# Convolutional attention, spectral autocorrelation attention and a two-choice mixture-of-experts layer

A Trainium2 kernel in raw Bass, and a series of changes to it. Each change is traced through the code, then its result is given.

The kernel is written as one instruction stream per engine, ordered by explicit semaphore waits over hand-placed SBUF views and the eight PSUM banks of `ps`. After the two attention stages, tokens are routed to eight experts and processed in 39 tiles: GpSimd gathers rows, TensorE multiplies, ScalarE applies Gelu, VectorE evacuates PSUM, and GpSimd scatters the results to DRAM. SyncE waits for every scatter, then loads the two expert rows of each token into `ygot`. VectorE adds six of the eight token pairs into `tt`, while ScalarE and GpSimd handle the two in `POOL_PAIRS`. TensorE turns the pairs in `TURN_ORDER`, ScalarE copies each turn into `outT`, and SyncE stores it.

## The inputs

The reference program's inputs, by name, type and shape:

~~~text
x: float32 [2, 256, 32, 32]
L0_conv_norm_w: float32 [256]
L0_conv_norm_b: float32 [256]
L0_conv_wq: float32 [256, 256]
L0_conv_bq: float32 [256]
L0_conv_wk: float32 [256, 256]
L0_conv_bk: float32 [256]
L0_conv_wv: float32 [256, 256]
L0_conv_bv: float32 [256]
L0_conv_wp: float32 [256, 256]
L0_conv_bp: float32 [256]
L1_attn_Wq: float32 [256, 256]
L1_attn_bq: float32 [256]
L1_attn_Wk: float32 [256, 256]
L1_attn_bk: float32 [256]
L1_attn_Wv: float32 [256, 256]
L1_attn_bv: float32 [256]
L1_attn_Wo: float32 [256, 256]
L1_attn_bo: float32 [256]
L1_ffn_Wg: float32 [256, 8]
L1_ffn_bg: float32 [8]
L1_ffn_W1: float32 [8, 256, 384]
L1_ffn_b1: float32 [8, 384]
L1_ffn_W2: float32 [8, 384, 256]
L1_ffn_b2: float32 [8, 256]
~~~

## The kernel

This version passes the check below. Parts that the changes do not touch are left out, as marked.

~~~python
from contextlib import ExitStack
import numpy as np
import concourse.bass as bass
from concourse import mybir
ALU = mybir.AluOpType
ACT = mybir.ActivationFunctionType
AX_X = mybir.AxisListType.X
F32 = mybir.dt.float32
F16 = mybir.dt.float16
U32 = mybir.dt.uint32
P = 128
B = 2
C = 256
CC = C // P
N = 1024
NT = N // P
HALF = N // 2
QUARTER = N // 4
HEADS = 8
DK = C // HEADS
TOPK = int(2 * np.log(N))
GROUP = C // 32
E = 8
H = 384
HC = H // P
T = B * N
TT = T // P
TILES = 2 * TT + E - 1
EPS_CONV = 1e-6
EPS_TOK = 1e-5
ATT_SCALE = 1.0 / 16
SPEC_SCALE = 1.0 / 32
ODD, EVEN = 4 * HALF, 2 * QUARTER
TAB = ODD + 2 * EVEN
def split16(a):
    hi = a.astype(np.float16)
    return hi, (a - hi.astype(np.float64)).astype(np.float16)
def dft_constants():
# ... lines 39 to 53 left out
    def forward(parts, length):
        m = np.concatenate(parts, 0).T
        return m.reshape(length // P, P, -1).transpose(1, 0, 2).reshape(P, -1)
    def inverse(parts):
        return np.stack(parts, 1).reshape(P, -1)
# ... lines 59 to 63 left out
    consts = np.concatenate([
        np.eye(P), (p[:, None] // GROUP == p[None, :] // GROUP) / float(GROUP),
        pair_mask, np.tile(np.arange(E), (P, 1)),
# ... lines 67 to 72 left out
    route[:, 2 * TILES + TT:] = np.tile(np.arange(TT) > 0, E)
    token = P * np.arange(TT)[None, :] + p[:, None]
    const16 = np.concatenate([np.eye(P), p[:, None] < p[None, :], np.ones((P, P)), np.tile(p, (P, 1)), token, token], 1)
# ... lines 76 to 81 left out
def conv_attn_moe_kernel(nc, g, out, debug=None):
    with ExitStack() as ctx:
        def sb(name, shape, dt=F32):
            return ctx.enter_context(nc.sbuf_tensor(name, shape, dt))
        def sem(name):
            return ctx.enter_context(nc.semaphore(name))
        def view(region, at_kb, dims, dt):
            size = int(np.prod(dims)) * (2 if dt == F32 else 1)
            flat = region[:, int(at_kb * 512):int(at_kb * 512) + size]
            if dt == F32:
                flat = flat.bitcast(F32)
            names = "abc"[:len(dims)]
            return flat.rearrange(f"p ({' '.join(names)}) -> p {' '.join(names)}", **dict(zip(names[1:], dims[1:]))) \
                if len(dims) > 1 else flat
        ps = ctx.enter_context(nc.psum_tensor("ps", [P, 8, 512], F32))
# ... lines 97 to 109 left out
        def odd(tab, k):
            return tab[:, 512 * k:512 * (k + 1)]
        def even(tab, which, k):
            o = ODD + which * EVEN + QUARTER * k
            return tab[:, o:o + QUARTER]
        late = sb("late", [P, 12 * 1024], F16)
        wraw = view(late, 0, [8, CC * C], F32)
        def raw(which, chunk):
            return wraw[:, which, chunk * C:(chunk + 1) * C]
        WQ, WK, WV, WP = range(4)
        prep = sb("prep", [P, 3 * 1024 + 256], F16)
        wpT = view(prep, 0, [CC, C], F32)
        A = [view(prep, 2 + i, [CC, C], F16) for i in range(2)]
        UW = [view(prep, 4 + 1.25 * i, [CC, C + 1], F16) for i in range(2)]
# ... lines 124 to 128 left out
        NW, NB, BQ, BK, BV = range(5)
# ... lines 130 to 175 left out
        Y = [view(late, 8 + 4 * i, [NT, C], F16) for i in range(2)]
# ... lines 177 to 180 left out
        RING, FIRST = [], {}
        SPLIT = 3
        def ring(name, n, taker, high=0):
            FIRST.setdefault(name, len(RING))
            RING.extend([(taker, high, name)] * n)
# ... lines 186 to 206 left out
        def bank_of(f):
            if f < len(RING0):
                return RING0[f]
            return RING1[f % 2] if f < PHASE2 else RING2[(f - PHASE2) % 8]
        def bank(f):
            return ps[:, bank_of(f), :]
        def taken_count(f):
            return sum(t == RING[f][0] for t, _, _ in RING[:f + 1])
        def high_count(f):
            return sum(hi for _, hi, _ in RING[:f + 1])
        filled, v_taken, a_taken, high_made = sem("filled"), sem("v_taken"), sem("a_taken"), sem("high_made")
        sums_full, sums_taken = sem("sums_full"), sem("sums_taken")
        def fills(name):
            return [f for f, (_, _, n) in enumerate(RING) if n == name]
        def wait_taken(eng, f):
            eng.wait_ge(v_taken if RING[f][0] == "V" else a_taken, taken_count(f))
        s_full, s_exp = sem("s_full"), sem("s_exp")
        x_in = [sem(f"x_in{q}") for q in range(B * CC)]
# ... lines 225 to 240 left out
        ACTV = nc.scalar.activation
        V, PL, PE = nc.vector, nc.gpsimd, nc.tensor
        xrows = nc.dram_tensor("token_rows_dram", (T, 2 * C), F16).ap()
        yrows = nc.dram_tensor("expert_rows_dram", (2 * T + TILES * P, C), F32).ap()
# ... lines 245 to 266 left out
        oh32 = view(work, 4, [2, TT * E], F32)
        slot = view(work, 5, [3, 2 * TT], F32)
        slot_u = view(work, 5.5, [3, 2 * TT], F32).bitcast(U32)
        onehot_p = view(tiles, 8, [2 * TT, P], F16)
        onehot_t = view(tiles, 0, [2 * TT, 2 * TILES], F16)
        pf = view(work, 6, [5, TILES], F32)
        idx = sb("idx", [P, 2, TILES], U32)
        wcmp = view(work, 7, [TILES * E + TILES + TILES], F16)
        gx = view(late, 0, [6, 2 * C], F16)
        hf = view(late, 6, [3, HC * P], F32)
        hh = [view(late, 10.5 + 2.25 * i, [3, HC * P], F16) for i in range(2)]
        xT = view(late, 15, [2, 4 * P], F16)
        ysb = view(late, 17, [4, C], F32)
        psx = [ps[:, 0, :], ps[:, 1, :]]
        psh = [ps[:, 2, 0:HC * P], ps[:, 3, 0:HC * P]]
        psy = [ps[:, 4, 0:C], ps[:, 5, 0:C]]
        ygot = view(l0, 0, [2, TT, C], F32)
        outT = view(l0, 32, [B * CC, N], F32)
        tt = t1[:, :, :, :].rearrange("p b j c -> p (b j) c")
        ffn_in, b1_in, b2_in = sem("ffn_in"), sem("b1_in"), sem("b2_in")
        stage_in = [sem("stage_in0"), sem("stage_in1")]
        we_high, we_low = sem("we_high"), sem("we_low")
        row_high, row_low, row_out = sem("row_high"), sem("row_low"), sem("row_out")
        gate_ready, gexp_ready, choice_ready, perm_part, idx_ready, where_ready = (
            sem(n) for n in ("gate_ready", "gexp_ready", "choice_ready", "perm_part", "idx_ready", "where_ready"))
        gates_ready, weighed, pool_added, pool_combined = sem("gates_ready"), sem("weighed"), sem("pool_added"), sem("pool_combined")
        POOL_PAIRS, TURN_ORDER = (1, 4), (0, 2, 1, 3, 5, 4, 6, 7)
        hot_ready, hot_weighed = sem("hot_ready"), sem("hot_weighed")
        gathered = [sem(f"gathered{k}") for k in range(6)]
        scattered = [sem(f"scattered{k}") for k in range(4)]
        x_turned, x_taken, hid_full, gelu_done, hid_high, hid_low, y_full, y_taken = (
            sem(n) for n in ("x_turned", "x_taken", "hid_full", "gelu_done", "hid_high", "hid_low", "y_full", "y_taken"))
        y_in = [sem(f"y_in{k}") for k in range(8)]
        combined, out_turned, out_taken = sem("combined"), sem("out_turned"), sem("out_taken")
        block = ctx.enter_context(nc.Block())
        @block.sync
        def _(sp):
            for b in range(B):
                for k in range(CC):
                    sp.dma_start(x_sb[b][:, k, :], g["x"][b].rearrange("(k p) a b -> k p (a b)", p=P)[k]).then_inc(x_in[b * CC + k], 16)
                if b == 0:
                    sp.dma_start(const[:, :], g["const_f32"]).then_inc(const_in, 16)
                    for n, name in enumerate(["L0_conv_norm_w", "L0_conv_norm_b", "L0_conv_bq", "L0_conv_bk", "L0_conv_bv"]):
                        sp.dma_start(cols[:, n, :], g[name].rearrange("(k p) -> p k", p=P), allow_slow_non_contiguous=True).then_inc(small_in, 16)
            for i, name in enumerate(["fwd_hi", "fwd_lo"]):
                sp.dma_start(fwd[i][:, :], g[name]).then_inc(fwd_in, 16)
            for i, name in enumerate(["inv_hi", "inv_lo"]):
                sp.dma_start(inv[i][:, :], g[name]).then_inc(inv_in, 16)
            sp.wait_ge(sums_full, B * NT)
            sp.dma_start(inv32, g["inv_f32"]).then_inc(inv32_in, 16)
            sp.dma_start(wg_sb[:, :, :], g["L1_ffn_Wg"].rearrange("(k p) e -> p k e", p=P)).then_inc(ffn_in, 16)
            for e in range(E):
                sp.dma_start(b1_sb[:, E - 1 - e, :], g["L1_ffn_b1"][e].rearrange("(k p) -> p k", p=P), allow_slow_non_contiguous=True).then_inc(b1_in, 16)
            def stage_load(n):
                if n == 0:
                    sp.wait_ge(filled, FIRST[f"U{B * NT - 1}"] + 1)
                if n >= 2:
                    sp.wait_ge(we_low, n - 1)
                w = g["L1_ffn_W2" if n % 2 else "L1_ffn_W1"][n // 2].rearrange("(k p) h -> p k h", p=P)
                sp.dma_start(stage[n % 2].rearrange("p (k h) -> p k h", k=HC if n % 2 else CC), w).then_inc(stage_in[n % 2], 16)
            for n in range(2):
                stage_load(n)
            sp.wait_ge(sums_full, B * NT)
            sp.wait_ge(u_ready, B * NT)
            sp.dma_start(const16, g["const_f16"]).then_inc(ffn_in, 16)
            sp.dma_start(route_f32, g["route_f32"]).then_inc(ffn_in, 16)
            for n in range(2, 8):
                stage_load(n)
            sp.wait_ge(spec_ready, B)
            for e in range(E):
                sp.dma_start(b2_all[:, E - 1 - e, :], g["L1_ffn_b2"][e].partition_broadcast(P)).then_inc(b2_in, 16)
            for b in range(B):
                for n in range(8, 14) if b == 0 else range(14, 16):
                    stage_load(n)
                sp.wait_ge(row_low, b + 1)
                sp.dma_start(xrows[b * N:(b + 1) * N, :].rearrange("(j p) c -> p j c", p=P), yn16[b]).then_inc(row_out, 16)
            for k in range(4):
                sp.wait_ge(scattered[k], 16 * len(range(k, TILES, 4)))
            for q in range(8):
                for c in range(2):
                    sp.dma_start(ygot[:, c, 2 * q:2 * q + 2, :],
                                 yrows[c * T + 2 * q * P:c * T + 2 * (q + 1) * P, :].rearrange("(j p) c -> p j c", p=P)).then_inc(y_in[q], 16)
            for b in range(B):
                for half in range(2):
                    sp.wait_ge(out_taken, 1 + max(TURN_ORDER.index(4 * b + 2 * half + i) for i in range(2)))
                    sp.dma_start(out[b].rearrange("(k p) a b -> p k (a b)", p=P)[:, :, half * HALF:(half + 1) * HALF],
                                 outT[:, b * CC:(b + 1) * CC, half * HALF:(half + 1) * HALF]).then_inc(out_sem, 16)
            sp.wait_ge(out_sem, 16 * 2 * B)
        @block.gpsimd
        def _(pool):
            PL.memset(half_neg[:, :], -0.5).then_inc(consts_made, 1)
            PL.memset(mean_of_all[:, :], 1.0 / C).then_inc(consts_made, 1)
            pool.dma_start(bp_all[:, :], g["L0_conv_bp"].partition_broadcast(P)).then_inc(late_in, 16)
            pool.dma_start(bo_all[:, :], g["L1_attn_bo"].partition_broadcast(P)).then_inc(late_in, 16)
            pool.dma_start(bg_all[:, :], g["L1_ffn_bg"].partition_broadcast(P)).then_inc(late_in, 16)
            for n, name in enumerate(["bq", "bk", "bv"]):
                pool.dma_start(qkv_row[:, n * C:(n + 1) * C], g[f"L1_attn_{name}"].rearrange("(a n) -> a n", a=1)).then_inc(late_in, 16)
            pool.wait_ge(consts_made, 2)
            def group_root(b):
                wait_taken(pool, fills(f"gn{b}")[1])
                PL.tensor_tensor(gn[:, 3, b * CC:(b + 1) * CC], gn[:, 5, b * CC:(b + 1) * CC], half_neg[:, 0:CC], ALU.pow).then_inc(root_ready, 1)
            group_root(0)
            def rstd(n):
                pool.wait_ge(var_ready, n + 1)
                PL.tensor_tensor(trs[:, 1, :], trs[:, 0, :], half_neg[:, :], ALU.pow).then_inc(rstd_ready, 1)
            for n in range(B * NT):
# ... lines 373 to 382 left out
                if n == 8:
                    rstd(0)
            def expert_low(n):
                pool.wait_ge(we_high, n + 1)
                o = (n % 2) * 2 * CC * H
                PL.tensor_tensor(experts[:, E - 1 - n // 2, o + CC * H:o + 2 * CC * H], stage[n % 2],
                                 experts[:, E - 1 - n // 2, o:o + CC * H], ALU.subtract).then_inc(we_low, 1)
            def rows_low(b):
                pool.wait_ge(row_high, b + 1)
                PL.tensor_tensor(yn16[b][:, :, C:2 * C], yn, yn16[b][:, :, 0:C], ALU.subtract).then_inc(row_low, 1)
            def cross_products(b):
                wait_taken(pool, fills(f"Q{b}")[-1])
                for n, (qi, ki) in enumerate([(1, 0), (0, 1)]):
                    PL.tensor_tensor(prod_pool[b][n], qk[:, qi::2, 0:C], qk[:, ki::2, C:2 * C], ALU.mult).then_inc(crossed, 1)
            def weigh_imaginary(b):
                pool.wait_ge(wh_ready, b + 1)
                vi = val[b][:, 1::2, :].rearrange("p a (h d) -> p a h d", d=DK)
                for n, row in enumerate((4, 3)):
                    w = wh[:, row, :].rearrange("p (a h) -> p a h", h=HEADS).unsqueeze(3).to_broadcast([P, 4, HEADS, DK])
                    PL.tensor_tensor(prod_pool[b][n].rearrange("p a (h d) -> p a h d", d=DK), vi, w, ALU.mult).then_inc(vi_weighed, 1)
            def context_low(b):
                pool.wait_ge(cx_high, CC * b + 1)
                PL.tensor_tensor(cx[1][:, 0, :], cx32[:, 0, :], cx[0][:, 0, :], ALU.subtract).then_inc(cx_low0, 1)
            def residual_bias(b):
                pool.wait_ge(xf32_ready, 2 * b + 2)
                PL.tensor_tensor(t1[:, b, :, :], t1[:, b, :, :], bo_all[:, :].unsqueeze(1).to_broadcast([P, NT, C]), ALU.add).then_inc(t_bo, 1)
            rstd(1)
            cross_products(0)
            residual_bias(0)
            residual_bias(1)
            weigh_imaginary(0)
            cross_products(1)
            for n in range(4):
                expert_low(n)
            context_low(0)
            for n in range(4, 8):
                expert_low(n)
            weigh_imaginary(1)
            for n in range(8, 10):
                expert_low(n)
            rstd(2)
            for n in range(10, 12):
                expert_low(n)
            context_low(1)
            rows_low(0)
            for n in range(12, 14):
                expert_low(n)
            rstd(3)
            rows_low(1)
            pool.wait_ge(hot_ready, 1)
            hot = onehot_t[:, :, TILES:]
            PL.tensor_tensor(onehot_t[:, :, 0:TILES], hot, token_id.unsqueeze(2).to_broadcast([P, 2 * TT, TILES]), ALU.mult).then_inc(hot_weighed, 1)
            pool.wait_ge(hot_weighed, 1)
            PL.tensor_tensor(hot[:, TT:, :], hot[:, TT:, :], hot[:, TT:, :], ALU.add).then_inc(hot_weighed, 1)
            for n in range(14, 2 * E):
                expert_low(n)
            pool.wait_ge(row_out, 16 * B)
            pool.wait_ge(idx_ready, 1)
            for i in range(TILES + 7):
                if i == 7:
                    pool.wait_ge(idx_ready, 2)
# ... lines 444 to 448 left out
                if s >= 0:
                    pool.wait_ge(y_taken, s + 1)
                    pool.indirect_dma_start(yrows, bass.IndirectOffsetOnAxis(idx[:, 1, s:s + 1], 0), ysb[:, s % 4, :], None).then_inc(scattered[s % 4], 16)
            for n, q in enumerate(POOL_PAIRS):
                pool.wait_ge(weighed, n + 1)
                js = slice(2 * q, 2 * q + 2)
                PL.tensor_tensor(ygot[:, 0, js, :], ygot[:, 0, js, :], ygot[:, 1, js, :], ALU.add).then_inc(pool_added, 1)
                pool.wait_ge(pool_added, n + 1)
                PL.tensor_tensor(tt[:, js, :], tt[:, js, :], ygot[:, 0, js, :], ALU.add).then_inc(pool_combined, 1)
        @block.scalar
        def _(act):
# ... lines 460 to 462 left out
            for n, name in enumerate(["Wq", "Wk", "Wv", "Wo"]):
                act.dma_start(wraw[:, 4 + n, :].rearrange("p (k c) -> p k c", k=CC),
                              g[f"L1_attn_{name}"].rearrange("(k p) c -> p k c", p=P)).then_inc(aw_in, 16)
            def make_high(f, dst, src, **kw):
                act.wait_ge(filled, f + 1)
                ACTV(dst, src, ACT.Identity, **kw).then_inc(high_made, 1)
            def take(f, dst, src, **kw):
                act.wait_ge(filled, f + 1)
                ACTV(dst, src, ACT.Identity, **kw).then_inc(a_taken, 1)
            def attn_weight_high(w):
                f = FIRST[f"attnW{w}"]
                dst = woW[0][:, :, :] if w == 3 else qkvW[0][:, :, w * C:(w + 1) * C]
                make_high(f, dst, bank(f).rearrange("p (k c) -> p k c", k=CC))
            def normalise(b):
                act.wait_ge(affine_ready, b + 1)
                if b:
                    act.wait_ge(h0_low, CC)
                for k in range(CC):
                    q = b * CC + k
                    ACTV(h32[:, k, :], x_sb[b][:, k, :], ACT.Identity, bias=gn[:, 7, q:q + 1],
                         scale=gn[:, 6, q:q + 1]).then_inc(h32_ready, 1)
            def z_high(b, m):
                wait_taken(act, FIRST["small"])
                for half in range(2):
                    f = FIRST[f"G{b}_{m}"] + half
                    make_high(f, z[b][0][:, m, half * 512:(half + 1) * 512], bank(f), bias=gq[:, m:m + 1])
            def x_high(b, m):
                for k in range(2):
                    f = FIRST[f"D{b}_{m}"] + k
                    make_high(f, xhat[0][:, m, k * 512:(k + 1) * 512], bank(f))
            def xf_hi(b):
                for i, part in enumerate((slice(0, 4), slice(4, 8))):
                    act.wait_ge(xf32_ready, 2 * b + i + 1)
                    ACTV(xf[0][:, part, :], xf32[b][:, part, :], ACT.Identity).then_inc(xf_high, 1)
            def take_qkv(b, chunks=range(NT)):
                for k in range(2 * chunks[0], 2 * chunks[-1] + 2):
                    f = fills(f"Q{b}")[k]
                    if k == 0 and b:
                        act.wait_ge(spec_ready, b)
                    dst = qk[:, k // 2, :] if k % 2 == 0 else val[b][:, k // 2, :]
                    take(f, dst, bank(f)[:, 0:512 if k % 2 == 0 else 256])
            def delays(b):
                act.wait_ge(peak_ready, b + 1)
                ACTV(dspace[b][2][0:HEADS, :], dspace[b][0][0:HEADS, :], ACT.Exp, bias=top[:, 16:17], scale=1.0 / (N * DK)).then_inc(exp_ready, 1)
            def y_hi(b):
                for i in range(2):
                    act.wait_ge(y_ready, 2 * b + i + 1)
                    ACTV(Y[0][:, i::2, :], Y32[:, i::2, :], ACT.Identity).then_inc(y_high, 1)
            def cx_hi(b):
                for m in range(CC):
                    wait_taken(act, FIRST[f"I{b}"] + 2 * m + 1)
                    ACTV(cx[0][:, m, :], cx32[:, m, :], ACT.Identity).then_inc(cx_high, 1)
            def expert_high(n):
                act.wait_ge(stage_in[n % 2], 16 * (n // 2 + 1))
                if n == 0:
                    act.wait_ge(sums_full, B * NT)
                if n == 4:
# ... lines 520 to 524 left out
                o = (n % 2) * 2 * CC * H
                ACTV(experts[:, E - 1 - n // 2, o:o + CC * H], stage[n % 2], ACT.Identity).then_inc(we_high, 1)
            def rows_high(b):
                act.wait_ge(shift_ready, b + 1)
                if b:
                    act.wait_ge(row_low, 1)
                for j in range(NT):
                    last = ACTV(yn[:, j, :], t1[:, b, j, :], ACT.Identity, bias=trs[:, 2, j:j + 1], scale=trs[:, 1, j:j + 1])
                last.then_inc(yn_ready, 1)
                act.wait_ge(yn_ready, b + 1)
                ACTV(yn16[b][:, :, 0:C], yn, ACT.Identity).then_inc(row_high, 1)
            def turned_tokens(b, parts=range(4)):
                for k in parts:
                    f = fills(f"YT{b}")[k]
                    take(f, tT[b][:, :, k * 2 * P:(k + 1) * 2 * P], bank(f).rearrange("p (k t) -> p k t", k=CC))
            normalise(0)
            f = FIRST["A"]
            make_high(f, A[0].rearrange("p k c -> p (k c)"), bank(f), scale=ATT_SCALE)
            z_high(0, 0)
            z_high(0, 1)
            f = FIRST["UW"]
            make_high(f, UW[0][:, :, 0:C], bank(f).rearrange("p (k c) -> p k c", k=CC))
            for n in range(B * NT):
# ... lines 548 to 552 left out
                if n >= 2:
                    act.wait_ge(p_low, n - 1)
                ACTV(prob[:, n % 2, :], psS, ACT.Exp, bias=sm[:, 2, n:n + 1], accum_out=sm[:, 3, n:n + 1]).then_inc(s_exp, 1)
                act.wait_ge(s_exp, n + 1)
                if n >= 2:
                    act.wait_ge(sums_full, n - 1)
                ACTV(Pt[0][:, n % 2, :], prob[:, n % 2, :], ACT.Identity).then_inc(p_high, 1)
                if n == 2:
                    normalise(1)
                if n in (3, 4):
                    act.wait_ge(h32_ready, CC + n - 2)
                    ACTV(h[1][0][:, n - 3, :], h32[:, n - 3, :], ACT.Identity).then_inc(h1_high, 1)
                if 1 <= n <= 4:
                    attn_weight_high(n - 1)
# ... lines 567 to 599 left out
            act.wait_ge(gate_ready, 1)
            ACTV(gt[:, 1, :], gt[:, 0, :], ACT.Exp).then_inc(gexp_ready, 1)
            act.wait_ge(b1_in, 16 * E)
            act.wait_ge(where_ready, 1)
            for s in range(TILES):
                e = act.value_load(where[0:1, s:s + 1], min_val=0, max_val=E - 1)
                act.wait_ge(hid_full, s + 1)
                if s >= 3:
                    act.wait_ge(hid_low, s - 2)
                for m in range(HC):
                    last = ACTV(hf[:, s % 3, m * P:(m + 1) * P], psh[s % 2][:, m * P:(m + 1) * P], ACT.Gelu,
                                bias=b1_sb[:, bass.ds(e, 1), m])
                last.then_inc(gelu_done, 1)
                act.wait_ge(gelu_done, s + 1)
                if s >= 3:
                    act.wait_ge(y_full, s - 2)
                ACTV(hh[0][:, s % 3, :], hf[:, s % 3, :], ACT.Identity).then_inc(hid_high, 1)
            def weigh(q):
                act.wait_ge(y_in[q], 32)
                for c in range(2):
                    for j in (2 * q, 2 * q + 1):
                        last = ACTV(ygot[:, c, j, :], ygot[:, c, j, :], ACT.Identity, scale=gt[:, 2 + c, j:j + 1])
                last.then_inc(weighed, 1)
            act.wait_ge(gates_ready, 1)
            weigh(POOL_PAIRS[0])
            for n, q in enumerate(TURN_ORDER):
                if n == 3:
                    weigh(POOL_PAIRS[1])
                act.wait_ge(out_turned, n + 1)
                ACTV(outT[:, (q // 4) * CC:(q // 4 + 1) * CC, (q % 4) * 2 * P:(q % 4 + 1) * 2 * P],
                     ps[:, 6 + n % 2, :].rearrange("p (k t) -> p k t", k=CC), ACT.Identity).then_inc(out_taken, 1)
        @block.vector
        def _(dve):
            steps = [0]
            def step(ins):
                steps[0] += 1
                ins.then_inc(v_step, 1)
                dve.wait_ge(v_step, steps[0])
            def full(f):
                dve.wait_ge(filled, f + 1)
            def low(f, dst, src, hi, scalar=1.0, op0=ALU.mult):
                full(f)
                dve.wait_ge(high_made, high_count(f))
                V.scalar_tensor_tensor(out=dst, in0=src, scalar=scalar, in1=hi, op0=op0, op1=ALU.subtract).then_inc(v_taken, 1)
# ... lines 644 to 654 left out
            def group_mean(b):
                q = slice(b * CC, (b + 1) * CC)
                f = fills(f"gn{b}")[0]
                full(f)
# ... lines 659 to 663 left out
            def group_affine(b):
                q = slice(b * CC, (b + 1) * CC)
                f = fills(f"gn{b}")[1]
                full(f)
# ... lines 668 to 696 left out
            def attn_weight_low(w):
                f = FIRST[f"attnW{w}"]
                dst = [woW[i][:, :, :] if w == 3 else qkvW[i][:, :, w * C:(w + 1) * C] for i in range(2)]
                low(f, dst[1], bank(f).rearrange("p (k c) -> p k c", k=CC), dst[0])
            def z_low(b, m):
                for half in range(2):
                    f = FIRST[f"G{b}_{m}"] + half
                    s = slice(half * 512, (half + 1) * 512)
                    low(f, z[b][1][:, m, s], bank(f), z[b][0][:, m, s], scalar=gq[:, m:m + 1], op0=ALU.add)
            def score_max(n):
                wait_taken(dve, FIRST[f"U{n}"])
                dve.wait_ge(s_full, n + 1)
                r = uT[:, n % 2, C:C + 1]
                step(V.reduce_max(sm[:, 0, n:n + 1], psS, AX_X))
                step(V.tensor_tensor(sm[:, 1, n:n + 1], sm[:, 0, n:n + 1], r, ALU.add))
                V.tensor_tensor(sm[:, 2, n:n + 1], r, sm[:, 1, n:n + 1], ALU.subtract).then_inc(bias_ready, 1)
# ... lines 713 to 720 left out
            def take_tokens(b):
                dve.wait_ge(sums_full, NT * (b + 1))
                for j in range(0, NT, 2):
                    V.tensor_tensor(t1[:, b, j:j + 2, :], psV[:, j:j + 2, :],
                                    bp_all[:, :].unsqueeze(1).to_broadcast([P, 2, C]), ALU.add).then_inc(sums_taken, 1)
                dve.wait_ge(sums_taken, (NT // 2) * (b + 1))
# ... lines 727 to 734 left out
            def token_norm(b):
                dve.wait_ge(rstd_ready, b + 1)
                for j in range(NT):
                    last = V.tensor_scalar(xn[:, j, :], t1[:, b, j, :], tmv[:, j, 0:1], trs[:, 1, j:j + 1],
                                           ALU.subtract, ALU.mult)
                step(last)
            def token_shift(b):
                dve.wait_ge(rstd_ready, B + b + 1)
                V.scalar_tensor_tensor(out=trs[:, 2, :], in0=tmv[:, :, 0], scalar=-1.0, in1=trs[:, 1, :],
                                       op0=ALU.mult, op1=ALU.mult).then_inc(shift_ready, 1)
            def fold_tokens(b):
                x32 = xf32[b]
                V.tensor_tensor(x32[:, 0:4, :], xn[:, 0:4, :], xn[:, 4:8, :], ALU.subtract)
                V.tensor_tensor(fold[b], xn[:, 0:4, :], xn[:, 4:8, :], ALU.add).then_inc(xf32_ready, 1)
                dve.wait_ge(xf32_ready, 2 * b + 1)
                V.tensor_tensor(x32[:, 4:6, :], fold[b][:, 0:2, :], fold[b][:, 2:4, :], ALU.subtract)
                V.tensor_tensor(x32[:, 6:8, :], fold[b][:, 0:2, :], fold[b][:, 2:4, :], ALU.add).then_inc(xf32_ready, 1)
            def xf_low(b):
                for i, part in enumerate((slice(0, 4), slice(4, 8))):
                    dve.wait_ge(xf_high, 2 * b + i + 1)
                    V.tensor_tensor(xf[1][:, part, :], xf32[b][:, part, :], xf[0][:, part, :], ALU.subtract).then_inc(xf_ready, 1)
            def x_low(b, m):
                for k in range(2):
                    f = FIRST[f"D{b}_{m}"] + k
                    s = slice(k * 512, (k + 1) * 512)
                    low(f, xhat[1][:, m, s], bank(f), xhat[0][:, m, s])
# ... lines 761 to 777 left out
            def delays(b):
                hs = slice(0, HEADS)
                corr, left, weight = (t[hs, :] for t in dspace[b][0:3])
                fe, fo = FIRST[f"C{b}"], FIRST[f"C{b}"] + 1
                ev, ep = even32[b][hs, 0:2, :], even32[b][hs, 2:4, :]
                full(fe)
                step(V.tensor_copy(ev[:, 0, :], bank(fe)[hs, QUARTER:512]))
                V.tensor_tensor(ep[:, 0, :], ev[:, 0, :], bank(fe)[hs, 0:QUARTER], ALU.add)
                V.tensor_tensor(ep[:, 1, :], ev[:, 0, :], bank(fe)[hs, 0:QUARTER], ALU.subtract).then_inc(v_taken, 1)
                wait_taken(dve, fe)
                full(fo)
                V.tensor_tensor(corr[:, 0:HALF], ep.rearrange("p a b -> p (a b)"), bank(fo)[hs, :], ALU.add)
                V.tensor_tensor(corr[:, HALF:N], ep.rearrange("p a b -> p (a b)"), bank(fo)[hs, :], ALU.subtract).then_inc(v_taken, 1)
                wait_taken(dve, fo)
                step(V.max(top[:, 0:8], corr))
                V.tensor_scalar(top[:, 16:17], top[:, 0:1], -1.0 / (N * DK), None, ALU.mult).then_inc(peak_ready, 1)
                step(V.match_replace(left, top[:, 0:8], corr, -3.0e38))
                step(V.max(top[:, 8:16], left))
                dve.wait_ge(exp_ready, b + 1)
                step(V.scalar_tensor_tensor(out=left, in0=corr, scalar=top[:, TOPK - 1:TOPK], in1=weight, op0=ALU.is_ge, op1=ALU.mult,
                                            accum_out=top[:, 17:18]))
                step(V.reciprocal(top[:, 18:19], top[:, 17:18]))
                V.tensor_scalar(by_sum[:, :], ident[hs, hs], top[:, 18:19], None, ALU.mult).then_inc(weight_ready, 1)
            def w_fold(b):
                f = FIRST[f"T{b}"]
# ... lines 803 to 811 left out
                step(V.tensor_copy(wT[0][:, :], fd))
                V.tensor_tensor(wT[1][:, :], fd, wT[0][:, :], ALU.subtract).then_inc(v_taken, 1)
            def apply_delays(b):
                f = FIRST[f"W{b}"]
# ... lines 816 to 825 left out
                def wide(ap):
                    return ap.unsqueeze(3).to_broadcast([P, 4, HEADS, DK])
                def heads(ap):
                    return ap.rearrange("p a (h d) -> p a h d", d=DK)
# ... lines 830 to 842 left out
            def inverse(b):
                for m in range(CC):
# ... lines 845 to 849 left out
                    V.tensor_tensor(ehalf[b][:, m, QUARTER:HALF], e0, bank(fe)[:, 0:QUARTER], ALU.add)
                    V.tensor_tensor(ehalf[b][:, m, HALF:HALF + QUARTER], e0, bank(fe)[:, 0:QUARTER], ALU.subtract).then_inc(v_taken, 1)
                    wait_taken(dve, fe)
                    full(fo)
                    ee = ehalf[b][:, m, QUARTER:HALF + QUARTER]
                    V.tensor_tensor(cx32[:, m, 0:HALF], ee, bank(fo), ALU.add)
                    V.tensor_tensor(cx32[:, m, HALF:N], ee, bank(fo), ALU.subtract).then_inc(v_taken, 1)
                dve.wait_ge(cx_high, CC * (b + 1))
                V.tensor_tensor(cx[1][:, 1, :], cx32[:, 1, :], cx[0][:, 1, :], ALU.subtract).then_inc(cx_low1, 1)
# ... lines 859 to 866 left out
            def gate_take(b):
                for half, f in enumerate(fills(f"gate{b}")):
                    full(f)
                    js = slice(b * NT + half * NT // 2, b * NT + (half + 1) * NT // 2)
                    V.tensor_tensor(sc[:, js, :], bank(f)[:, 0:NT // 2 * E].rearrange("p (j e) -> p j e", e=E),
                                    trs[:, 1, half * NT // 2:(half + 1) * NT // 2].unsqueeze(2).to_broadcast([P, NT // 2, E]), ALU.mult).then_inc(v_taken, 1)
                    wait_taken(dve, f)
            def gate_order(b):
# ... lines 875 to 882 left out
            def by_tile(ap):
                return ap.rearrange("p (j e) -> p j e", e=E)
            def by_expert(ap):
                return ap.rearrange("p (e j) -> p e j", e=E)
# ... lines 887 to 946 left out
            def take_gathered(s):
                dve.wait_ge(x_turned, s + 1)
                if s >= 2:
                    dve.wait_ge(hid_full, s - 1)
                V.tensor_copy(xT[:, s % 2, :], psx[s % 2]).then_inc(x_taken, 1)
            def hidden_low(s):
                dve.wait_ge(hid_high, s + 1)
                if s >= 3:
                    dve.wait_ge(y_full, s - 2)
                V.tensor_tensor(hh[1][:, s % 3, :], hf[:, s % 3, :], hh[0][:, s % 3, :], ALU.subtract).then_inc(hid_low, 1)
            def take_result(s):
                e = dve.value_load(where[0:1, s:s + 1], min_val=0, max_val=E - 1)
                dve.wait_ge(y_full, s + 1)
                if s >= 4:
                    dve.wait_ge(scattered[s % 4], 16 * (s // 4))
                V.tensor_tensor(ysb[:, s % 4, :], psy[s % 2], b2_all[:, bass.ds(e, 1), :].rearrange("p a c -> p (a c)"), ALU.add).then_inc(y_taken, 1)
            def combine():
                for q in range(8):
                    if q in POOL_PAIRS:
                        continue
                    dve.wait_ge(y_in[q], 32)
                    for c in range(2):
                        for j in (2 * q, 2 * q + 1):
                            last = V.scalar_tensor_tensor(out=tt[:, j, :], in0=ygot[:, c, j, :], scalar=gt[:, 2 + c, j:j + 1],
                                                          in1=tt[:, j, :], op0=ALU.mult, op1=ALU.add)
                        if c == 0:
                            step(last)
                    last.then_inc(combined, 1)
            z_low(0, 0)
            z_low(0, 1)
            f = FIRST["UW"]
            low(f, UW[1][:, :, 0:C], bank(f).rearrange("p (k c) -> p k c", k=CC), UW[0][:, :, 0:C])
            for n in range(B * NT + 1):
                if n >= 1:
                    weigh_values(n - 1)
                if n < B * NT:
                    score_max(n)
                if n == 0:
                    channel_stats(1)
                if n == 1:
                    group_mean(1)
# ... lines 988 to 1048 left out
        def _(pe):
# ... lines 1050 to 1078 left out
            def hl(pair, *ix):
                return tuple(t[ix] for t in pair)
            S = slice(None)
            def group_means(b):
                pe.wait_ge(mean_ready, b + 1)
                PE.matmul(fill(f"gn{b}")[:, 0:CC], blockdiag, mv[:, b * CC:(b + 1) * CC, 0], start=True, stop=True).then_inc(filled, 1)
            def group_spreads(b):
                pe.wait_ge(spread_ready, b + 1)
                PE.matmul(fill(f"gn{b}")[:, 0:CC], blockdiag, gn[:, 4, b * CC:(b + 1) * CC], start=True, stop=True).then_inc(filled, 1)
            def attn_weight(w):
                if w == 0:
# ... lines 1090 to 1121 left out
            def project_queries(b, m):
                pe.wait_ge(h1_low if b else h0_low, CC)
                if b == 0:
                    wait_taken(pe, FIRST["A"])
                for half in range(2):
                    s = slice(half * 512, (half + 1) * 512)
                    product(fill(f"G{b}_{m}"), [(hl(A, S, k, slice(m * P, (m + 1) * P)), hl(h[b], S, k, s)) for k in range(CC)]).then_inc(filled, 1)
            def project_values(n):
                b, i = n // NT, n % NT
# ... lines 1131 to 1185 left out
                def sp_(chunk):
                    return spec[:, chunk % 2, (chunk // 2) * HEADS:(chunk // 2 + 1) * HEADS]
# ... lines 1188 to 1225 left out
            def out_project(b, chunks=range(NT)):
                pe.wait_ge(cx_low0, b + 1)
                pe.wait_ge(cx_low1, b + 1)
                for j in chunks:
                    product(fill(f"O{b}")[:, 0:C], [(hl(cx, S, k, slice(j * P, (j + 1) * P)), hl(woW, S, k, S)) for k in range(CC)]).then_inc(filled, 1)
            def turn_tokens(b, k):
                wait_taken(pe, fills(f"O{b}")[2 * k + 1])
                dst = fill(f"YT{b}")
                for m in range(CC):
                    for a in range(2):
                        last = PE.transpose(dst[:, m * 2 * P + a * P:m * 2 * P + (a + 1) * P], t1[:, b, 2 * k + a, m * P:(m + 1) * P], ident)
                last.then_inc(filled, 1)
            def gate(b, half):
                wait_taken(pe, FIRST["wgm"])
                wait_taken(pe, fills(f"YT{b}")[2 * half + 1])
                dst = fill(f"gate{b}")
                for j in range(NT // 2):
# ... lines 1243 to 1280 left out
            def read_where(i):
                n = min(8, TILES - i)
                _, at_expert[i % 16:i % 16 + n] = nc.values_load_multi_w_load_instructions(
                    where[0:1, i:i + n], engines=(mybir.EngineType.PE,), min_val=0, max_val=E - 1,
                    skip_runtime_bounds_check_because="VectorE holds them between 0 and E - 1")
# ... lines 1286 to 1338 left out
            dst = fill("rank")
            PE.matmul(dst[:, 0:TT * E], before, oh[:, 2, :], start=True, stop=True)
            PE.matmul(dst[:, TT * E:2 * TT * E], all_ones, oh[:, 2, :], start=True, stop=True).then_inc(filled, 1)
            dst = fill("perm")
            for q in range(2 * TT):
                if q == 0:
                    pe.wait_ge(hot_weighed, 2)
                if q % 8 == 0:
                    pe.wait_ge(perm_part, q // 8 + 1)
                last = PE.matmul(dst[:, 0:2 * TILES], onehot_p[:, q, :], onehot_t[:, q, :], start=(q == 0), stop=(q == 2 * TT - 1))
            last.then_inc(filled, 1)
            pe.wait_ge(idx_ready, 1)
# ... lines 1351 to 1353 left out
            for i in range(TILES + 3):
                if i < TILES:
                    turn_gathered(i)
                first = hidden(i - 1) if 0 <= i - 1 < TILES else iter(())
                second = results(i - 3) if 0 <= i - 3 < TILES else iter(())
                for n in range(3 * HC):
                    next(first, None)
                    next(second, None)
                    next(first, None)
                    if n == 4 and 0 < i < TILES and i % 8 == 0:
                        read_where(i)
                for _ in first:
                    pass
                for _ in second:
                    pass
            for n, q in enumerate(TURN_ORDER):
                if q in POOL_PAIRS:
                    pe.wait_ge(pool_combined, POOL_PAIRS.index(q) + 1)
                else:
                    pe.wait_ge(combined, q + 1 - sum(p < q for p in POOL_PAIRS))
                if n >= 2:
                    pe.wait_ge(out_taken, n - 1)
                for a in range(2):
                    for m in range(CC):
                        last = PE.transpose(ps[:, 6 + n % 2, m * 2 * P + a * P:m * 2 * P + (a + 1) * P], tt[:, 2 * q + a, m * P:(m + 1) * P], ident)
                last.then_inc(out_turned, 1)
_INS = ['x', 'L0_conv_norm_w', 'L0_conv_norm_b', 'L0_conv_wq', 'L0_conv_bq', 'L0_conv_wk', 'L0_conv_bk',
        'L0_conv_wv', 'L0_conv_bv', 'L0_conv_wp', 'L0_conv_bp', 'L1_attn_Wq', 'L1_attn_bq', 'L1_attn_Wk',
        'L1_attn_bk', 'L1_attn_Wv', 'L1_attn_bv', 'L1_attn_Wo', 'L1_attn_bo', 'L1_ffn_Wg', 'L1_ffn_bg',
        'L1_ffn_W1', 'L1_ffn_b1', 'L1_ffn_W2', 'L1_ffn_b2']
def kernel(**inputs):
    import numpy as _np
    import concourse.bacc as _bacc
    from concourse import mybir as _mybir
    from concourse.bass_utils import run_bass_kernel_spmd as _run
    nc = _bacc.Bacc("TRN2", target_bir_lowering=False, num_devices=1)
    arrays, tensors = {}, {}
    given = {name: _np.ascontiguousarray(inputs[name]) for name in _INS}
    for name, a in {**given, **dft_constants()}.items():
        arrays[f"in_{name}_dram"] = a
        tensors[name] = nc.dram_tensor(f"in_{name}_dram", a.shape, _mybir.dt.from_np(a.dtype), kind="ExternalInput").ap()
    out = nc.dram_tensor("out_0_dram", (B, C, 32, 32), _mybir.dt.float32, kind="ExternalOutput").ap()
    conv_attn_moe_kernel(nc, tensors, out)
    r = _run(nc, [arrays], core_ids=[0])
    return r.results[0]["out_0_dram"]
~~~

## The check

Each version is built for the chip and then run in the instruction-level simulator with its race detector on. The run must end, and the outputs must be finite and agree with the reference within bounds. A version can fail by a data race (a PSUM bank conflict among them), a semaphore race, a deadlock, NaN or inf, wrong values, a read of memory that it has not written, or a refusal by the build. The simulator fills memory that was never written with NaN and refuses most reads of bytes that still belong to an earlier tile.

## Change 1, to the kernel above

~~~diff
--- before.py
+++ after.py
@@ -276,6 +276,10 @@
         hf = view(late, 6, [3, HC * P], F32)
         hh = [view(late, 10.5 + 2.25 * i, [3, HC * P], F16) for i in range(2)]
         xT = view(late, 15, [2, 4 * P], F16)
+        def out_part(q):
+            return outT[:, (q // 4) * CC:(q // 4 + 1) * CC, (q % 4) * 2 * P:(q % 4 + 1) * 2 * P]
+        def out_bank(n):
+            return ps[:, n, :].rearrange("p (k t) -> p k t", k=CC)
         ysb = view(late, 17, [4, C], F32)
         psx = [ps[:, 0, :], ps[:, 1, :]]
         psh = [ps[:, 2, 0:HC * P], ps[:, 3, 0:HC * P]]
@@ -290,14 +294,15 @@
         gate_ready, gexp_ready, choice_ready, perm_part, idx_ready, where_ready = (
             sem(n) for n in ("gate_ready", "gexp_ready", "choice_ready", "perm_part", "idx_ready", "where_ready"))
         gates_ready, weighed, pool_added, pool_combined = sem("gates_ready"), sem("weighed"), sem("pool_added"), sem("pool_combined")
+        OUT_PAIRS = ((0, 1), (2, 3), (4, 5), (6,), (7,))
         POOL_PAIRS, TURN_ORDER = (1, 4), (0, 2, 1, 3, 5, 4, 6, 7)
         hot_ready, hot_weighed = sem("hot_ready"), sem("hot_weighed")
         gathered = [sem(f"gathered{k}") for k in range(6)]
         scattered = [sem(f"scattered{k}") for k in range(4)]
         x_turned, x_taken, hid_full, gelu_done, hid_high, hid_low, y_full, y_taken = (
             sem(n) for n in ("x_turned", "x_taken", "hid_full", "gelu_done", "hid_high", "hid_low", "y_full", "y_taken"))
-        y_in = [sem(f"y_in{k}") for k in range(8)]
-        combined, out_turned, out_taken = sem("combined"), sem("out_turned"), sem("out_taken")
+        y_in = [[sem(f"y{c + 1}_in{q}") for q in range(8)] for c in range(2)]
+        combined, out_turned, out_taken, last_taken = sem("combined"), sem("out_turned"), sem("out_taken"), sem("last_taken")
         block = ctx.enter_context(nc.Block())
         @block.sync
         def _(sp):
@@ -345,13 +350,14 @@
             for q in range(8):
                 for c in range(2):
                     sp.dma_start(ygot[:, c, 2 * q:2 * q + 2, :],
-                                 yrows[c * T + 2 * q * P:c * T + 2 * (q + 1) * P, :].rearrange("(j p) c -> p j c", p=P)).then_inc(y_in[q], 16)
-            for b in range(B):
-                for half in range(2):
-                    sp.wait_ge(out_taken, 1 + max(TURN_ORDER.index(4 * b + 2 * half + i) for i in range(2)))
-                    sp.dma_start(out[b].rearrange("(k p) a b -> p k (a b)", p=P)[:, :, half * HALF:(half + 1) * HALF],
-                                 outT[:, b * CC:(b + 1) * CC, half * HALF:(half + 1) * HALF]).then_inc(out_sem, 16)
-            sp.wait_ge(out_sem, 16 * 2 * B)
+                                 yrows[c * T + 2 * q * P:c * T + 2 * (q + 1) * P, :].rearrange("(j p) c -> p j c", p=P)).then_inc(y_in[c][q], 16)
+            for pairs in OUT_PAIRS:
+                b, of = pairs[0] // 4, slice(pairs[0] % 4 * 2 * P, (pairs[-1] % 4 + 1) * 2 * P)
+                sp.wait_ge(out_taken, 1 + max(TURN_ORDER.index(q) for q in pairs))
+                if TURN_ORDER[-1] in pairs:
+                    sp.wait_ge(last_taken, 1)
+                sp.dma_start(out[b].rearrange("(k p) a b -> p k (a b)", p=P)[:, :, of], outT[:, b * CC:(b + 1) * CC, of]).then_inc(out_sem, 16)
+            sp.wait_ge(out_sem, 16 * len(OUT_PAIRS))
         @block.gpsimd
         def _(pool):
             PL.memset(half_neg[:, :], -0.5).then_inc(consts_made, 1)
@@ -615,8 +621,8 @@
                     act.wait_ge(y_full, s - 2)
                 ACTV(hh[0][:, s % 3, :], hf[:, s % 3, :], ACT.Identity).then_inc(hid_high, 1)
             def weigh(q):
-                act.wait_ge(y_in[q], 32)
                 for c in range(2):
+                    act.wait_ge(y_in[c][q], 16)
                     for j in (2 * q, 2 * q + 1):
                         last = ACTV(ygot[:, c, j, :], ygot[:, c, j, :], ACT.Identity, scale=gt[:, 2 + c, j:j + 1])
                 last.then_inc(weighed, 1)
@@ -626,8 +632,8 @@
                 if n == 3:
                     weigh(POOL_PAIRS[1])
                 act.wait_ge(out_turned, n + 1)
-                ACTV(outT[:, (q // 4) * CC:(q // 4 + 1) * CC, (q % 4) * 2 * P:(q % 4 + 1) * 2 * P],
-                     ps[:, 6 + n % 2, :].rearrange("p (k t) -> p k t", k=CC), ACT.Identity).then_inc(out_taken, 1)
+                ks = slice(0, 1 if n == 7 else CC)
+                ACTV(out_part(q)[:, ks, :], out_bank(n)[:, ks, :], ACT.Identity).then_inc(out_taken, 1)
         @block.vector
         def _(dve):
             steps = [0]
@@ -964,14 +970,16 @@
                 for q in range(8):
                     if q in POOL_PAIRS:
                         continue
-                    dve.wait_ge(y_in[q], 32)
                     for c in range(2):
+                        dve.wait_ge(y_in[c][q], 16)
                         for j in (2 * q, 2 * q + 1):
                             last = V.scalar_tensor_tensor(out=tt[:, j, :], in0=ygot[:, c, j, :], scalar=gt[:, 2 + c, j:j + 1],
                                                           in1=tt[:, j, :], op0=ALU.mult, op1=ALU.add)
                         if c == 0:
                             step(last)
                     last.then_inc(combined, 1)
+                dve.wait_ge(out_turned, 9)
+                V.tensor_copy(out_part(TURN_ORDER[-1])[:, 1, :], out_bank(0)[:, 1, :]).then_inc(last_taken, 1)
             z_low(0, 0)
             z_low(0, 1)
             f = FIRST["UW"]
@@ -1371,11 +1379,13 @@
                     pe.wait_ge(pool_combined, POOL_PAIRS.index(q) + 1)
                 else:
                     pe.wait_ge(combined, q + 1 - sum(p < q for p in POOL_PAIRS))
-                if n >= 2:
-                    pe.wait_ge(out_taken, n - 1)
-                for a in range(2):
-                    for m in range(CC):
-                        last = PE.transpose(ps[:, 6 + n % 2, m * 2 * P + a * P:m * 2 * P + (a + 1) * P], tt[:, 2 * q + a, m * P:(m + 1) * P], ident)
+                for m in range(CC):
+                    apart = m == 1 and n == 7
+                    if apart:
+                        last.then_inc(out_turned, 1)
+                        pe.wait_ge(out_taken, 1)
+                    for a in range(2):
+                        last = PE.transpose(ps[:, 0 if apart else n, m * 2 * P + a * P:m * 2 * P + (a + 1) * P], tt[:, 2 * q + a, m * P:(m + 1) * P], ident)
                 last.then_inc(out_turned, 1)
 _INS = ['x', 'L0_conv_norm_w', 'L0_conv_norm_b', 'L0_conv_wq', 'L0_conv_bq', 'L0_conv_wk', 'L0_conv_bk',
         'L0_conv_wv', 'L0_conv_bv', 'L0_conv_wp', 'L0_conv_bp', 'L1_attn_Wq', 'L1_attn_bq', 'L1_attn_Wk',
~~~

The change gives each output turn its own PSUM bank, splits the last pair between ScalarE and VectorE, gives each half of `ygot` its own `y_in` semaphore, and stores the output in five DMAs. Two things are to be checked: whether every earlier access to banks 0 to 5 has finished before the turns write them, and whether `out_turned`, `out_taken` and `last_taken` cover both halves of the last pair.

SyncE loads `ygot` after `scattered` waits that cover all 39 tiles, and each scatter waits `y_taken`, which follows VectorE's read of `psy`. Turn 0 awaits `combined` of 1, behind those loads, so banks 4 and 5 are read out. The same results come from the `xT` that `take_gathered` copied out of banks 0 and 1. ScalarE reads banks 2 and 3 in its tile loop and passes `gelu_done` of 39 before `weigh(POOL_PAIRS[0])`; turn 2 awaits `pool_combined` of 1, which follows `weighed` of 1. All six banks are free when turned into.

Turns 0 to 6 add 7 to `out_turned`. Turn 7 adds one after its first half in bank 7 and one after its second half in bank 0, the latter behind `out_taken` of 1, ScalarE's read of turn 0. Matmuls complete in program order (the Trainium skill, "TensorE: Matmul & The Clock Gate"). ScalarE copies on 8 and VectorE on 9, from different banks. The store of pair 7 waits `out_taken` of 8 and `last_taken` of 1, so both halves are covered.

Verdict: it passes the check.

Result: the version passed the check.

## Change 2, to the kernel above

~~~diff
--- before.py
+++ after.py
@@ -348,7 +348,7 @@
                                  yrows[c * T + 2 * q * P:c * T + 2 * (q + 1) * P, :].rearrange("(j p) c -> p j c", p=P)).then_inc(y_in[q], 16)
             for b in range(B):
                 for half in range(2):
-                    sp.wait_ge(out_taken, 1 + max(TURN_ORDER.index(4 * b + 2 * half + i) for i in range(2)))
+                    sp.wait_ge(out_taken, 4 * b + 2 * half + 2)
                     sp.dma_start(out[b].rearrange("(k p) a b -> p k (a b)", p=P)[:, :, half * HALF:(half + 1) * HALF],
                                  outT[:, b * CC:(b + 1) * CC, half * HALF:(half + 1) * HALF]).then_inc(out_sem, 16)
             sp.wait_ge(out_sem, 16 * 2 * B)
@@ -415,20 +415,22 @@
             for n in range(4):
                 expert_low(n)
             context_low(0)
-            for n in range(4, 8):
+            for n in range(4, 6):
                 expert_low(n)
             weigh_imaginary(1)
-            for n in range(8, 10):
+            for n in range(6, 8):
                 expert_low(n)
             rstd(2)
-            for n in range(10, 12):
+            for n in range(8, 10):
                 expert_low(n)
             context_low(1)
             rows_low(0)
+            rstd(3)
+            for n in range(10, 12):
+                expert_low(n)
+            rows_low(1)
             for n in range(12, 14):
                 expert_low(n)
-            rstd(3)
-            rows_low(1)
             pool.wait_ge(hot_ready, 1)
             hot = onehot_t[:, :, TILES:]
             PL.tensor_tensor(onehot_t[:, :, 0:TILES], hot, token_id.unsqueeze(2).to_broadcast([P, 2 * TT, TILES]), ALU.mult).then_inc(hot_weighed, 1)
@@ -504,6 +506,9 @@
             def delays(b):
                 act.wait_ge(peak_ready, b + 1)
                 ACTV(dspace[b][2][0:HEADS, :], dspace[b][0][0:HEADS, :], ACT.Exp, bias=top[:, 16:17], scale=1.0 / (N * DK)).then_inc(exp_ready, 1)
+            def w_high(b):
+                f = FIRST[f"T{b}"]
+                make_high(f, wT[0][:, :], bank(f)[:, 0:NT * HEADS])
             def y_hi(b):
                 for i in range(2):
                     act.wait_ge(y_ready, 2 * b + i + 1)
~~~

The change replaces the computed `out_taken` thresholds of the output stores with a formula, reorders part of GpSimd's sequence, and adds a function `w_high`. Two things are to be checked: whether every wait in GpSimd's new order can be met without its own later work, and whether each `out_taken` threshold covers both pairs that the store reads from `outT`, given `TURN_ORDER`.

`expert_low` still runs in ascending n. `rows_low(1)` now precedes `expert_low(12)` and waits `row_high` of 2 from `rows_high(1)`, which needs `row_low` of 1 and `shift_ready` of 2; `token_shift(1)` needs `rstd_ready` of 4. `rows_low(0)` and `rstd(3)` stand ahead of it. `stage_load(13)` needs `we_low` of 12, given by `expert_low(11)`, also ahead. These prerequisites form no circle. `w_high` is only defined; the diff adds no call.

ScalarE adds one to `out_taken` per copy, in the order 0, 2, 1, 3, 5, 4, 6, 7. The new thresholds are 2, 4, 6 and 8. Four copies include pairs 2 and 3, six include 4 and 5, and eight include 6 and 7.

The first store reads columns 0 to 511 of `outT`, which are pairs 0 and 1. At a count of 2 the copied pairs are 0 and 2. Pair 1 is the third copy: it waits only for `out_turned` of 3 and writes columns 256 to 511. The store is already free to read those bytes, and nothing orders it against that write, so the two race.

Verdict: it fails with a data race.

Result: the version failed with a data race.

~~~text
RaceCondition: Single-core race (core 0)
WRITE(l0) without proper synchronization with prior op READ(l0) that updates out_sem to 16, but this WRITE only waited on out_sem >= 0. The prior op is SDMA packets on HWDGE queue of SP (qSPDynamicHW) engines 0,1,2,3,4,5,6,7,8,9,10,11,12,13,14,15 (#68 on engine 0).
Prior Instruction I-146 :  SP DMACopy wait:S[out_taken]>=2 out=[dt.float32@out_0_dram_set:[[1024, 128], [131072, 2], [1, 512]]] in=[dt.float32@l0_set+8192:[[12288, 128], [1024, 2], [1, 512]]] queue=qSPDynamicHW mode=Copy oob_is_err=True cce_op=AluOpType.bypass single_packet=False ant_dge_precooked=True  update:S[out_sem]+=16
[cut]
~~~

## Change 3, on top of change 1

~~~diff
--- before.py
+++ after.py
@@ -294,8 +294,8 @@
         gate_ready, gexp_ready, choice_ready, perm_part, idx_ready, where_ready = (
             sem(n) for n in ("gate_ready", "gexp_ready", "choice_ready", "perm_part", "idx_ready", "where_ready"))
         gates_ready, weighed, pool_added, pool_combined = sem("gates_ready"), sem("weighed"), sem("pool_added"), sem("pool_combined")
-        OUT_PAIRS = ((0, 1), (2, 3), (4, 5), (6,), (7,))
-        POOL_PAIRS, TURN_ORDER = (1, 4), (0, 2, 1, 3, 5, 4, 6, 7)
+        OUT_PAIRS = ((0, 1), (2, 3), (6,), (4, 5), (7,))
+        POOL_PAIRS, TURN_ORDER = (1, 5), (0, 2, 1, 3, 4, 6, 5, 7)
         hot_ready, hot_weighed = sem("hot_ready"), sem("hot_weighed")
         gathered = [sem(f"gathered{k}") for k in range(6)]
         scattered = [sem(f"scattered{k}") for k in range(4)]
@@ -978,8 +978,8 @@
                         if c == 0:
                             step(last)
                     last.then_inc(combined, 1)
-                dve.wait_ge(out_turned, 9)
-                V.tensor_copy(out_part(TURN_ORDER[-1])[:, 1, :], out_bank(0)[:, 1, :]).then_inc(last_taken, 1)
+                dve.wait_ge(out_turned, 8)
+                V.tensor_copy(out_part(TURN_ORDER[-1])[:, 1, :], out_bank(7)[:, 1, :]).then_inc(last_taken, 1)
             z_low(0, 0)
             z_low(0, 1)
             f = FIRST["UW"]
~~~

The change makes pair 5 rather than 4 a GpSimd pair, reorders the turns and stores to suit, and has VectorE's last copy wait for `out_turned` of 8 and read bank 7. Two things are to be checked: whether the second half of the last pair is in bank 7 at that count, and whether the `combined` and `pool_combined` waits match the new orders.

For turn 7 TensorE transposes the m = 0 half into columns 0 to 255 of bank 7 and adds the eighth `out_turned`. With `apart` true it then waits `out_taken` of 1, transposes the m = 1 half into bank 0, and adds the ninth. VectorE's `V.tensor_copy` is released at 8 and reads columns 256 to 511 of bank 7, which turn 7 never writes. ScalarE's copy for n = 7 is released by the same eighth increment and also reads bank 7, over the same 128 partitions. Neither engine waits for the other. Two engines reading one bank and quadrant together collide even at disjoint columns (the Trainium skill, "PSUM — Partial Sum Buffer"). The missing half is a second fault, in the values of the output; the unordered reads are met first.

`combine` runs pairs 0, 2, 3, 4, 6, 7, and TensorE awaits `combined` of 1 to 6 for them; pairs 1 and 5 await `pool_combined` of 1 and 2. Those counts match, so the race lies in bank 7 alone.

Verdict: it fails with a data race.

Result: the version failed with a data race.

~~~text
PsumBankConflict: PSUM bank conflict (core 0): Activation READ(ps) and the earlier DVE READ(ps) both use PSUM bank 7, partitions 0-31, and nothing orders them: the earlier instruction is DVE instruction #643 and engine Activation is only synchronized with DVE instructions through #642. Two engines may not access one 2048-byte PSUM bank within the same 32-partition quadrant at the same time, reads included and whether or not their bytes overlap (here partitions 0-127 on DVE and 0-127 on Activation): the bank is one single-ported RAM per partition and the hardware does not arbitrate. On trn2 the NEFF runs to completion and NRT reports TRAINIUM_NC_ERROR_TYPE_PSUM_COLLISION (NRT_EXEC_COMPLETED_WITH_ERR, code 1004), a colliding read can return corrupted data and a colliding Activation or DVE write is mostly dropped; measured for every pairing of a PE write, an Activation read or write and a DVE read or write in one block, clean across quadrants and across banks. Order the two with a semaphore wait, or put them on different banks. (neuron-cc's scheduler fences such pairs, in a pass concourse does not run; Tile serializes the accesses to each PSUM bank.)
[cut]
~~~

## Change 4, on top of change 1

~~~diff
--- before.py
+++ after.py
@@ -294,8 +294,8 @@
         gate_ready, gexp_ready, choice_ready, perm_part, idx_ready, where_ready = (
             sem(n) for n in ("gate_ready", "gexp_ready", "choice_ready", "perm_part", "idx_ready", "where_ready"))
         gates_ready, weighed, pool_added, pool_combined = sem("gates_ready"), sem("weighed"), sem("pool_added"), sem("pool_combined")
-        OUT_PAIRS = ((0, 1), (2, 3), (4, 5), (6,), (7,))
-        POOL_PAIRS, TURN_ORDER = (1, 4), (0, 2, 1, 3, 5, 4, 6, 7)
+        OUT_PAIRS = ((0, 1), (2, 3), (6,), (4, 5), (7,))
+        POOL_PAIRS, TURN_ORDER = (1, 5), (0, 2, 1, 3, 4, 6, 5, 7)
         hot_ready, hot_weighed = sem("hot_ready"), sem("hot_weighed")
         gathered = [sem(f"gathered{k}") for k in range(6)]
         scattered = [sem(f"scattered{k}") for k in range(4)]
@@ -629,7 +629,7 @@
             act.wait_ge(gates_ready, 1)
             weigh(POOL_PAIRS[0])
             for n, q in enumerate(TURN_ORDER):
-                if n == 3:
+                if n == 4:
                     weigh(POOL_PAIRS[1])
                 act.wait_ge(out_turned, n + 1)
                 ks = slice(0, 1 if n == 7 else CC)
~~~

The change makes pair 5 rather than 4 a GpSimd pair, reorders `TURN_ORDER` and `OUT_PAIRS` to suit, and moves ScalarE's second `weigh` one turn later. Two things are to be checked: whether the `combined` and `pool_combined` counts that TensorE awaits still name the pair being turned, and whether `weigh(POOL_PAIRS[1])` is issued before any ScalarE wait that depends on it.

`combine` now skips pairs 1 and 5, so `combined` rises for 0, 2, 3, 4, 6, 7 in that order. TensorE's expression `q + 1 - sum(p < q for p in POOL_PAIRS)` gives 1, 2, 3, 4, 5, 6 for those pairs. GpSimd adds pairs 1 and 5 in `POOL_PAIRS` order, and `POOL_PAIRS.index(q) + 1` gives 1 and 2. Each count names the pair turned. The stores wait for `out_taken` of 3, 4, 6, 7 and 8, which match the positions in the new `TURN_ORDER`; pair 7 is still last, so `last_taken` still guards its second half.

Pair 5 is turned at n = 6 and needs `pool_combined` of 2, hence `weighed` of 2. ScalarE issues `weigh(POOL_PAIRS[1])` at n = 4, before its waits for `out_turned` of 5, 6 and 7. The only waits before it in that loop are `out_turned` of 1 to 4, for pairs 0, 2, 1 and 3, which need `combined` up to 3 and `pool_combined` of 1. The first `weigh` supplies the latter. Its own `y_in` waits are met by loads that SyncE issues before any store, so no wait depends on later ScalarE work.

Verdict: it passes the check.

Result: the version passed the check.

## Change 5, on top of change 4

~~~diff
--- before.py
+++ after.py
@@ -629,11 +629,11 @@
             act.wait_ge(gates_ready, 1)
             weigh(POOL_PAIRS[0])
             for n, q in enumerate(TURN_ORDER):
-                if n == 4:
+                if n == 3:
                     weigh(POOL_PAIRS[1])
                 act.wait_ge(out_turned, n + 1)
-                ks = slice(0, 1 if n == 7 else CC)
-                ACTV(out_part(q)[:, ks, :], out_bank(n)[:, ks, :], ACT.Identity).then_inc(out_taken, 1)
+                ACTV(outT[:, (q // 4) * CC:(q // 4 + 1) * CC, (q % 4) * 2 * P:(q % 4 + 1) * 2 * P],
+                     ps[:, 6 + n % 2, :].rearrange("p (k t) -> p k t", k=CC), ACT.Identity).then_inc(out_taken, 1)
         @block.vector
         def _(dve):
             steps = [0]
~~~

The change moves ScalarE's second `weigh` one turn earlier and has its output copy read bank `6 + n % 2` and write both halves of every pair. Two things are to be checked: whether the bank that ScalarE reads is the one TensorE filled for that turn, and whether the last pair's second half in `outT` has one writer or ordered writers.

TensorE writes turn n into bank n, except turn 7's second half, which goes into bank 0, while ScalarE's copy now reads bank `6 + n % 2`. These agree only at n = 6 and, for the first half of the pair, at n = 7. Turn 6 is pair 5, and TensorE enters it on `pool_combined` of 2; its wait on `out_taken` occurs only inside turn 7. `pool_combined` of 2 follows `weighed` of 2, which ScalarE adds at n = 3 before that turn's copy. TensorE is therefore ordered after the copies for n = 0, 1 and 2 and no later one.

The copy for n = 4 reads bank 6 once `out_turned` is 5. TensorE raises it to 5, does turn 5 on `combined` of 5, then writes bank 6 for turn 6 without waiting for that copy. The read and the write share a bank and all partitions with no order, which the Trainium skill ("PSUM — Partial Sum Buffer") names a collision.

At n = 7 ScalarE writes both halves of pair 7 in `outT` on a count of 8, and VectorE writes the second half on 9, with no wait between them. These unordered writers are a further fault, reached at the last turn.

Verdict: it fails with a data race.

Result: the version failed with a data race.

~~~text
PsumBankConflict: PSUM bank conflict (core 0): PE WRITE(ps) and the earlier Activation READ(ps) both use PSUM bank 6, partitions 0-31, and nothing orders them: the earlier instruction is Activation instruction #342 and engine PE is only synchronized with Activation instructions through #340. Two engines may not access one 2048-byte PSUM bank within the same 32-partition quadrant at the same time, reads included and whether or not their bytes overlap (here partitions 0-127 on Activation and 0-127 on PE): the bank is one single-ported RAM per partition and the hardware does not arbitrate. On trn2 the NEFF runs to completion and NRT reports TRAINIUM_NC_ERROR_TYPE_PSUM_COLLISION (NRT_EXEC_COMPLETED_WITH_ERR, code 1004), a colliding read can return corrupted data and a colliding Activation or DVE write is mostly dropped; measured for every pairing of a PE write, an Activation read or write and a DVE read or write in one block, clean across quadrants and across banks. Order the two with a semaphore wait, or put them on different banks. (neuron-cc's scheduler fences such pairs, in a pass concourse does not run; Tile serializes the accesses to each PSUM bank.)
[cut]
~~~
